# A change to a kernel

A Trainium2 kernel in raw Bass. Each change is traced through the code before it is run; then its result is given, and at the end why.

## The inputs

From the reference program:

~~~python
kernel_name = 'mk_seq_postln_d2_jaxref_r8_0048f4'
~~~

The reference program's inputs, by name, type and shape:

~~~text
L0_attn_x: float32 [2, 1024, 128]
L0_attn_w_q: float32 [128, 1024]
L0_attn_w_kv: float32 [128, 2048]
L0_attn_w_out: float32 [1024, 128]
L0_attn_b_out: float32 [128]
L0_attn_scale: float32 [1, 16, 1, 1]
L0_ffn_gate_w: float32 [8, 128]
L0_ffn_wg: float32 [8, 512, 128]
L0_ffn_wu: float32 [8, 512, 128]
L0_ffn_wd: float32 [8, 128, 512]
L1_attn_a_log: float32 [128, 16]
L1_attn_b: float32 [128, 16]
L1_attn_c: float32 [128, 16]
L1_attn_dt_w: float32 [128, 128]
L1_attn_dt_b: float32 [128]
L1_attn_conv_w: float32 [128, 1, 3]
L1_attn_conv_b: float32 [128]
L1_ffn_router_w: float32 [8, 128]
L1_ffn_w_fc: float32 [8, 512, 128]
L1_ffn_w_proj: float32 [8, 128, 512]
L1_ffn_shared_fc: float32 [512, 128]
L1_ffn_shared_proj: float32 [128, 512]
~~~

## The kernel

This version passes the check below. Parts that the changes do not touch are left out, as marked.

~~~python
import concourse.bass as bass
from concourse import mybir
from contextlib import ExitStack
F32 = mybir.dt.float32
F16 = mybir.dt.float16
BF16 = mybir.dt.bfloat16
U32 = mybir.dt.uint32
ALU = mybir.AluOpType
ACT = mybir.ActivationFunctionType
AX = mybir.AxisListType.X
P = 128
B, S, D = 2, 1024, 128
T = B * S
NT = T // P
H, DH = 16, 64
QKV = 3 * DH
E = 8
FF = 512
NC = FF // P
DS = 16
EPS = 1e-5
def high(ap):
    return ap.bitcast(BF16)
def wait(eng, sem, count):
    if not isinstance(count, int) or count > 0:
        eng.wait_ge(sem, count)
# ... lines 27 to 52 stand in the diff
    return TURN_AT[j]
def at_slot(place, s, n=PJ):
    return next((j for j in range(n) if place(j) == s), None)
def before(place, s, n=PJ):
    return sum(place(j) < s for j in range(n))
def turn_slot(u):
    return OUT_TURN_AT[u]
def out_slot(u):
    return OUT_AT[u]
def out_unit(s, place):
    for back in (0, 1):
        if (u := at_slot(place, s + 2 * SLOTS * back)) is not None:
            return back, u
    return None
def out_before(s, place):
    return before(place, s) + before(place, s + 2 * SLOTS) - PJ
# ... lines 69 to 77 left out
class Constants:
# ... lines 79 to 85 left out
    def sync(self, eng):
# ... lines 87 to 94 left out
        for b in range(B):
            eng.dma_start(t["xs"][b].rearrange("(j p) c -> p j c", p=P),
                          t["zero"][:, :].unsqueeze(1).to_broadcast([P, TILES, 2 * D])).then_inc(self.s_cleared, 16)
# ... lines 98 to 102 left out
    def gpsimd(self, eng):
# ... lines 104 to 110 left out
        eng.affine_select(out=t["tri16"][:, :], in_=t["ones16"][:, :], compare_op=ALU.is_gt, fill=0.0, base=0,
                          pattern=[[1, P]], channel_multiplier=-1).then_inc(self.s_made, 1)
        eng.wait_ge(self.s_made, 5)
        eng.tensor_scalar(t["starts"][:, :], t["iota"][:, 0:E], float(P), None, ALU.mult).then_inc(self.s_made, 1)
    def vector(self, eng):
        t, s_sum = self.t, self.s_sum
        eng.wait_ge(self.s_loaded, 16 * 9)
        eng.tensor_scalar(self.na[:, :], self.al[:, :], -1.0, None, ALU.mult).then_inc(s_sum, 1)
        eng.scalar_tensor_tensor(out=t["bc"][:, :], in0=self.bb[:, :], scalar=DT_RANGE, in1=self.cc[:, :], op0=ALU.mult,
                                 op1=ALU.mult).then_inc(s_sum, 1)
# ... lines 121 to 124 left out
        eng.tensor_tensor(self.na[:, :], self.mxa[:, :], self.ln[:, :], ALU.add).then_inc(s_sum, 1)
        eng.wait_ge(s_sum, 5)
        eng.tensor_scalar(t["A_step"][:, :], self.na[:, :], -DT_RANGE, None, ALU.mult).then_inc(s_sum, 1)
        eng.tensor_scalar(t["A_least"][:, :], self.na[:, :], -DT_MIN, None, ALU.mult).then_inc(s_sum, 1)
    def scalar(self, eng):
        eng.wait_ge(self.s_sum, 4)
        eng.activation(self.en[:, :], self.ab[:, :], ACT.Exp).then_inc(self.s_exp, 1)
        eng.wait_ge(self.s_exp, 1)
        eng.activation(self.ln[:, :], self.en[:, :], ACT.Ln, bias=1.0).then_inc(self.s_exp, 1)
def attention(nc, io, t):
    es = ExitStack()
    sem = Semaphores(nc, "at")
    def sb(name, shape, dt):
        return es.enter_context(nc.sbuf_tensor(name, shape, dt))
    def ps(name, shape, dt):
        return es.enter_context(nc.psum_tensor(name, shape, dt))
    with es:
        w_hi = sb("w_hi", [P, H * QKV], F16)
        w_lo = sb("w_lo", [P, H * QKV], F16)
        xT_hi = sb("xT_hi", [P, T], F16)
        xT_lo = sb("xT_lo", [P, T], F16)
        wo = sb("wo", [P, H // 2 * D], F32)
        esc = sb("esc", [P, H], F32)
        scl = sb("scl", [P, H], F32)
        cur_esc = sb("cur_esc", [P, 2], F32)
        cur_nesc = sb("cur_nesc", [P, 2], F32)
        raw = sb("raw", [P, 4, 4, QKV], F32)
        sq = sb("sq", [P, 2, 4, 2, DH], F32)
        ss = sb("ss", [P, 2, 4, 2], F32)
        rn = sb("rn", [P, 2, 4, 2], F32)
        nrm = sb("nrm", [P, 2, 4, 2, DH], F32)
        stk = sb("stk", [P, 4, 4, STK], F16)
        QK = sb("QK", [P, 2, 3, T], F16)
        V = sb("V", [P, 2, NT, VW], F16)
# ... lines 159 to 165 stand in the diff
        half = t["half"]
        bout = sb("bout", [P, D], F32)
        w_f32 = QK[:, 1, :, :].rearrange("p k t -> p (k t)").bitcast(F32)
        xT_f32 = Pr[:, 0:2, :, :].rearrange("p a b c -> p (a b c)")
        ss2 = sb("ss2", [P, 2, 4, 2], F32)
        wst = sb("wst", [P, 2 * FF], F32)
        SC = [ps(f"SC{i}", [P, KT, QW], F32) for i in range(2)]
        OP = [ps(f"OP{i}", [P, 512], F32) for i in range(2)]
        M0 = ps("M0", [P, 512], F32)
# ... lines 175 to 179 left out
        s_w_high = sem("s_w_high")
        s_w_low = sem("s_w_low")
        s_x_high = sem("s_x_high")
        s_x_low = sem("s_x_low")
        s_scales = sem("s_scales")
        s_head_scale = sem("s_head_scale")
# ... lines 186 to 192 stand in the diff
        s_projected = sem("s_projected")
        s_raw_read = sem("s_raw_read")
# ... lines 195 to 201 stand in the diff
        s_v_low = sem("s_v_low")
        s_qk_high = sem("s_qk_high")
        s_k_copied = sem("s_k_copied")
# ... lines 205 to 211 stand in the diff
        s_out_added = sem("s_out_added")
        s_residual = sem("s_residual")
        s_half = sem("s_half")
        s_up_loaded = sem("s_up_loaded")
        s_up_high = sem("s_up_high")
        s_up_low = sem("s_up_low")
        s_ident = sem("s_ident")
        s_turned_read_vector = sem("s_turned_read_vector")
        s_turned_read_scalar = sem("s_turned_read_scalar")
        constants = Constants(nc, t, io, sb, sem)
        block = es.enter_context(nc.Block())
# ... lines 223 to 233 stand in the diff
                    constants(eng)
        def projection_bank(h, j):
            return OP[0] if isinstance(h, int) and h == 0 and j % 2 else M0
# ... lines 237 to 243 stand in the diff
            return not (isinstance(i, int) and 2 * i + s // SLOTS >= H - 1)
        def started(i, back):
            return not (isinstance(i, int) and i - back < 0)
        def exists(i, back):
            return started(i, back) and not (ended(i) and not back)
        @block.sync
        def _(eng):
            for c in range(WCH):
                eng.dma_start(w_f32[:, chunk(c)], io["wqkv"][:, chunk(c)]).then_inc(s_w_loaded[c], 16)
                if c == 0:
# ... lines 254 to 256 left out
                    eng.dma_start(scl[:, :], io["scale"].partition_broadcast(P)).then_inc(s_loaded["scl"], 16)
# ... lines 258 to 262 left out
                wait(eng, s_up_low, 2 * i)
                eng.dma_start(wst[:, :], io["up0"][:, bass.ds(2 * FF * i, 2 * FF)]).then_inc(s_up_loaded, 16)
            load(0)
            with eng.Fori(1, H // 2 - 1) as i:
                load(i)
            load(H // 2 - 1)
# ... lines 269 to 280 stand in the diff
                    tile = 2 * j + r
                    out = projection_bank(h, j)[:, QKV * r:QKV * r + QKV]
                    hi, lo = xT_hi[:, P * tile:P * tile + P], xT_lo[:, P * tile:P * tile + P]
                    wh, wl = w_hi[:, bass.ds(QKV * h, QKV)], w_lo[:, bass.ds(QKV * h, QKV)]
                    eng.matmul(out, hi, wh, start=True, stop=False)
                    eng.matmul(out, hi, wl, start=False, stop=False)
                    mm = eng.matmul(out, lo, wh, start=False, stop=True)
                mm.then_inc(s_projected, 1)
            def transposes(h, j):
                g = j // 2
                wait(eng, s_qk_high, 4 * h + g + 1)
                wait(eng, s_k_copied, 4 * h + g + 1)
                wait(eng, s_qk_low, 4 * h + g + 1)
                m1 = M1[:, :].bitcast(F16)
                for kind in range(3):
                    at = (0, 2 * DH, 3 * DH)[kind]
                    for r in range(2):
                        mm = eng.transpose(m1[:, (2 * kind + r) * P:(2 * kind + r + 1) * P],
                                           stk[:, g, 2 * (j % 2) + r, at:at + P], ident16[:, :])
                mm.then_inc(s_turned, 1)
            def scores(i, s):
                n, h, b = 32 * i + s, 2 * i + s // SLOTS, s // SLOTS
# ... lines 303 to 310 stand in the diff
                    rhs = QK[:, b, 0, bat * S + q * QW:bat * S + q * QW + QW]
                    out = SC[s % 2][:, kt, :]
                    eng.matmul(out, QK[:, b, 1, key:key + P], rhs, start=True, stop=False)
                    mm = eng.matmul(out, QK[:, b, 2, key:key + P], rhs, start=False, stop=True)
                mm.then_inc(s_scores, 1)
            def av(i, s):
# ... lines 317 to 334 stand in the diff
                        eng.matmul(OP[u % 2][:, at:at + 129], hi, V[:, b, tile, 0:129],
                                   start=first, stop=False, skip_group_check=True)
                        mm = eng.matmul(OP[u % 2][:, at:at + 65], lo, V[:, b, tile, 0:65],
                                        start=False, stop=last, skip_group_check=True)
                mm.then_inc(s_av_products, 1)
            def out_transposes(i, u):
                wait(eng, s_outputs, 16 * i + 8 + u + 1)
# ... lines 342 to 344 left out
            def out_product(i, u):
                wait(eng, s_out_turned_read, 8 * i + u + 1)
# ... lines 347 to 350 left out
            def slot(i, s):
                h, sh = 2 * i + s // SLOTS, s % SLOTS
                pj, tp = before(proj_slot, sh), before(tp_slot, sh)
                if not prepares(i, s):
                    pj, tp = (0, 0) if ended(i) or s >= SLOTS else (pj, tp)
                nh = H if not prepares(i, s) else h + 1
                if isinstance(i, int) and i == 0 and s == SLOTS:
                    eng.wait_ge(s_w_low, WCH)
                if not ended(i):
                    scores(i, s)
                if s >= LAG and not ended(i):
                    av(i, s - LAG)
                elif s < LAG and started(i, 1):
                    av(i - 1, s + 2 * SLOTS - LAG)
                if (x := out_unit(s, turn_slot)) and exists(i, x[0]):
                    m1_free(nh, tp, i, s)
                    out_transposes(i - x[0], x[1])
                if (x := out_unit(s, out_slot)) and exists(i, x[0]):
                    if ended(i):
# ... lines 370 to 376 stand in the diff
                        m0_free(h + 1, j, i, s)
                        proj(h + 1, j)
                    if (j := at_slot(tp_slot, sh)) is not None:
                        m1_free(h + 1, j, i, s)
                        transposes(h + 1, j)
            eng.wait_ge(s_w_low, 1)
            eng.wait_ge(s_ident, 4)
            for j in range(PJ):
                eng.wait_ge(s_x_low, j // (PJ // 2) + 1)
                wait(eng, s_squares, j - 1)
                proj(0, j)
            for j in range(PJ):
                m1_free(0, j, 0, 0)
# ... lines 390 to 394 left out
        def _(eng):
            def read_proj(h, hb, j):
                J, G, g, b = 8 * h + j, 4 * h + j // 2, j // 2, j // 2 % 2
                r = 2 * (j % 2)
                wait(eng, s_projected, J + 1)
                if j % 2 == 0:
                    wait(eng, s_normalized, G - 3)
                    wait(eng, s_v_low, G - 3)
                    wait(eng, s_square_sums, G - 1)
                m0 = projection_bank(h, j)[:, 0:2 * QKV].rearrange("p (r c) -> p r c", r=2)
                eng.activation(raw[:, g, r:r + 2, :], m0, ACT.Copy).then_inc(s_raw_read, 1)
                eng.activation(sq[:, b, r:r + 2, :, :], m0[:, :, 0:2 * DH].rearrange("p r (k d) -> p r k d", k=2),
                               ACT.Square).then_inc(s_squares, 1)
            def high_values(h, hb, g):
                wait(eng, s_raw_read, 8 * h + 2 * g + 2)
                wait(eng, s_av_products, SLOTS * (h - 1))
                eng.activation(V[:, hb, 4 * g:4 * g + 4, 0:DH], raw[:, g, :, 2 * DH:QKV], ACT.Copy).then_inc(
                    s_v_high, 1)
            def read_transposes(h, hb, j):
                wait(eng, s_turned, 8 * h + j + 1)
                eng.activation(QK[:, hb, :, 2 * P * j:2 * P * j + 2 * P],
                               M1[:, :].bitcast(F16)[:, 0:6 * P].rearrange("p (k c) -> p k c", k=3),
                               ACT.Copy).then_inc(s_turned_read_scalar, 1)
            def read_out_transposes(i, u):
# ... lines 419 to 438 stand in the diff
                    eng.wait_ge(s_w_low, WCH)
                if not ended(i):
# ... lines 441 to 451 stand in the diff
                    high_up(i, UP_HIGH_AT.index(s))
            def high_up(i, c):
                wait(eng, s_up_loaded, 16 * i + 16)
                eng.activation(t["w0h"][:, bass.ds(2 * FF * i + FF * c, FF)], wst[:, FF * c:FF * c + FF],
                               ACT.Copy).then_inc(s_up_high, 1)
# ... lines 457 to 465 stand in the diff
                eng.wait_ge(s_x_loaded[m], 16)
                eng.activation(xT_hi[:, cs], xT_f32[:, cs], ACT.Copy).then_inc(s_x_high, 1)
            eng.wait_ge(s_loaded["scl"], 16)
            eng.activation(esc[:, :], scl[:, :], ACT.Exp).then_inc(s_scales, 1)
            for j in range(PJ):
# ... lines 471 to 473 left out
            for c in range(1, WCH):
                eng.wait_ge(s_w_loaded[c], 16)
                eng.activation(w_hi[:, chunk(c)], w_f32[:, chunk(c)], ACT.Copy).then_inc(s_w_high, 1)
            for j in range(1, PJ, 2):
                read_transposes(0, 0, j)
            eng.wait_ge(s_x_low, 2)
            heads(eng, slot, constants.scalar)
        @block.vector
        def _(eng):
            def square_sums(h, hb, g):
                G, b = 4 * h + g, g % 2
# ... lines 485 to 491 stand in the diff
                wait(eng, s_inverse_norms, G + 1)
                wait(eng, s_raw_read, 8 * h + 2 * g + 2)
                wait(eng, s_qk_high, G - 1)
                wait(eng, s_qk_low, G - 1)
                qk = raw[:, g, :, 0:2 * DH].rearrange("p t (k d) -> p t k d", k=2)
                eng.tensor_tensor(nrm[:, b, :, :, :], qk, rn[:, b, :, :].unsqueeze(3).to_broadcast([P, 4, 2, DH]),
                                  ALU.mult).then_inc(s_normalized, 1)
            def high_parts(h, hb, g):
                G, b = 4 * h + g, g % 2
                wait(eng, s_normalized, G + 1)
                wait(eng, s_turned, 8 * (h - 1) + 2 * g + 2)
                out = stk[:, g, :, 0:4 * DH].rearrange("p t (k x) -> p t k x", k=2)[:, :, :, 0:DH]
# ... lines 504 to 511 stand in the diff
                                M1[:, 0:3 * P].bitcast(U32).rearrange("p (k c) -> p k c", k=3)).then_inc(
                                    s_turned_read_vector, 1)
            def low_probs(i, s):
# ... lines 515 to 522 stand in the diff
                eng.tensor_tensor(w_lo[:, chunk(c)], w_f32[:, chunk(c)], w_hi[:, chunk(c)],
                                  ALU.subtract).then_inc(s_w_low, 1)
            def start_residual():
# ... lines 526 to 562 stand in the diff
                        start_residual()
                if (x := out_unit(s, out_slot)) and exists(i, x[0]):
                    if isinstance(i, int) and i < 2:
                        eng.wait_ge(s_residual, 1)
                    add_out(i - x[0], x[1])
                if prepares(i, s):
# ... lines 569 to 577 stand in the diff
                wait(eng, s_up_high, 2 * i + c + 1)
                at = bass.ds(2 * FF * i + FF * c, FF)
                eng.tensor_tensor(t["w0l"][:, at], wst[:, FF * c:FF * c + FF], t["w0h"][:, at],
                                  ALU.subtract).then_inc(s_up_low, 1)
            eng.memset(V[:, :, :, DH:DH + 1], 1.0).then_inc(s_ones, 1)
# ... lines 583 to 585 left out
            for m in range(2):
                cs = slice(S * m, S * m + S)
                eng.wait_ge(s_x_high, m + 1)
                eng.tensor_tensor(xT_lo[:, cs], xT_f32[:, cs], xT_hi[:, cs], ALU.subtract).then_inc(s_x_low, 1)
            eng.wait_ge(s_scales, 1)
            head_scale(0, 0)
            square_sums(0, 0, 0)
            for g in range(4):
                if g < 3:
                    square_sums(0, 0, g + 1)
                normalize(0, 0, g)
                high_parts(0, 0, g)
                copy_keys(0, 0, g)
                if g:
                    low_weights(g)
                    read_transposes(0, 0, 2 * (g - 1))
            read_transposes(0, 0, 6)
# ... lines 603 to 623 stand in the diff
                                      s_outputs, 1)
            def inverse_norms(h, hb, g):
                G, b = 4 * h + g, g % 2
# ... lines 627 to 637 stand in the diff
                wait(eng, s_v_high, G + 1)
                v = V[:, hb, 4 * g:4 * g + 4, :]
                eng.tensor_tensor(v[:, :, DH + 1:2 * DH + 1], raw[:, g, :, 2 * DH:QKV], v[:, :, 0:DH],
                                  ALU.subtract).then_inc(s_v_low, 1)
            def low_parts(h, hb, g):
                G, b = 4 * h + g, g % 2
                wait(eng, s_qk_high, G + 1)
                both = stk[:, g, :, 0:4 * DH].rearrange("p t (k x) -> p t k x", k=2)
# ... lines 646 to 660 stand in the diff
                    if s >= 4 and not ended(i):
                        divide(i, s - 4)
                    elif s < 4 and started(i, 1):
                        divide(i - 1, s + 2 * SLOTS - 4)
            for m in (t["ident16"], t["ident32"]):
                eng.memset(m[:, :], 0.0).then_inc(s_ident, 1)
            eng.memset(half[:, :], -0.5).then_inc(s_half, 1)
# ... lines 668 to 673 left out
            inverse_norms(0, 0, 0)
            for g in range(4):
                if g < 3:
                    inverse_norms(0, 0, g + 1)
# ... lines 678 to 698 left out
    for phase, first in enumerate((0, TILES, SPARSE_2, SPARSE_3)):
# ... lines 700 to 702 left out
def sorted_before(u):
    return sum(sorted_tile(v) is not None for v in range(u))
def shared_tile(u):
    for b, first in enumerate((SHARED_0, SHARED_1)):
# ... lines 707 to 709 left out
def shared_before(u):
    return sum(shared_tile(v) is not None for v in range(u))
def chunk_tiles(c):
    return slice(CHUNK * c, min(CHUNK * c + CHUNK, TILES))
def mixtures(nc, io, t, out):
    es = ExitStack()
    sem = Semaphores(nc, "mx")
    with es:
        def sb(name, shape, dt):
            return es.enter_context(nc.sbuf_tensor(name, shape, dt))
# ... lines 720 to 765 left out
        (s_stats, s_mv, s_ve, s_rstd, s_nmr, s_rows, s_turned, s_xT, s_xl, s_state_added) = (
# ... lines 767 to 792 left out
        def _(eng):
            def load(ph, c):
                J = TILES * ph
# ... lines 796 to 800 left out
            def store(ph, j):
                J = TILES * ph + j
                eng.wait_ge(s_down_read, J + 1)
                eng.dma_start(ys[ph % 2][P * j:P * j + P, :], yb[:, J % YR, :]).then_inc(s_y_stored[J % YR], 16)
            def store_out(b):
                n = 6 + b
                rows = out[b].rearrange("(t p) d -> p t d", p=P)
                for h in range(2):
                    eng.wait_ge(s_rows, TB * n + 4 * h + 4)
                    at = TB * b + 4 * h
                    eng.dma_start(rows[:, 4 * h:4 * h + 4, :], x[:, at:at + 4, :]).then_inc(s_out, 16)
# ... lines 812 to 834 left out
        def _(eng):
            def turn(l, b):
                n = 2 * l + b
                for h in range(2):
# ... lines 839 to 841 left out
                    elif l == 2:
# ... lines 843 to 845 left out
                    elif n:
# ... lines 847 to 850 left out
                    mm.then_inc(s_turned, 1)
# ... lines 852 to 858 left out
            def ranks(ph):
# ... lines 860 to 862 left out
                at = route_bank(ph)[:, TB * E:TB * E + (TB + 1) * E]
                n = (TB + 1) * E
                eng.matmul(at, t["tri16"][:, :], mask, start=True, stop=False, skip_group_check=True)
                for k in range(1, TB + 1):
                    mm = eng.matmul(at[:, E * k:n], t["ones16"][:, :], mask[:, 0:n - E * k], start=False, stop=k == TB,
                                    skip_group_check=True)
                mm.then_inc(s_ranks, 1)
            def sorted_turn(u):
                ph, j = sorted_tile(u)
                J = TILES * ph + j
# ... lines 873 to 893 left out
            def up_products(u):
# ... lines 895 to 899 left out
                else:
# ... lines 901 to 904 left out
                    xh, xlo = high(xT[:, cols])[:, 1::2], xl[:, cols]
# ... lines 906 to 910 left out
                for c in range(NC):
                    o = AB[u % 2][:, P * c:P * c + P]
                    at = bass.ds((2 - l) * first + P * c, P)
                    eng.matmul(o, wh[:, at], xh, start=True, stop=False)
                    eng.matmul(o, wh[:, at], xlo, start=False, stop=False)
                    mm = eng.matmul(o, wl[:, at], xh, start=False, stop=True)
                mm.then_inc(s_gate_products, 1)
                if l == 0:
                    wait(eng, s_hidden, u - 1)
                    for c in range(NC):
                        o = UB[u % 2][:, P * c:P * c + P]
                        at = bass.ds(2 * first + FF + P * c, P)
                        eng.matmul(o, wh[:, at], xh, start=True, stop=False)
                        eng.matmul(o, wh[:, at], xlo, start=False, stop=False)
                        mm = eng.matmul(o, wl[:, at], xh, start=False, stop=True)
# ... lines 926 to 1005 left out
        def _(eng):
            def rows(l, b):
                n = 2 * l + b
                for k in range(TB):
                    eng.wait_ge(s_nmr, 2 * n + k // 4 + 1)
                    xk = x[:, TB * b + k, :]
                    eng.activation(xk, xk, ACT.Identity, bias=nmr[:, b, k:k + 1], scale=rstd[:, b, k:k + 1]).then_inc(
                        s_rows, 1)
            def read(l, b):
                n = 2 * l + b
                for h in range(2):
                    eng.wait_ge(s_turned, 2 * n + h + 1)
                    at = b * S + 512 * h
                    eng.activation(xT[:, at:at + 512], turn_bank(l, b, h)[:, :], ACT.Copy).then_inc(s_xT, 1)
            def split_high(ph):
                l, b = ph // 2, ph % 2
                eng.wait_ge(s_rows, TB * (4 * l + b) + TB)
                eng.activation(split[:, b, :, 0:D], x[:, TB * b:TB * b + TB, :], ACT.Copy).then_inc(s_split_high, 1)
            def weights(ph):
                b = ph % 2
                eng.wait_ge(s_differences, ph + 1)
                eng.activation(ex[:, b, :], df[:, b, :], ACT.Exp).then_inc(s_exp, 1)
            def w1_high(e):
                eng.wait_ge(s_w1_loaded, 16)
                eng.activation(w1h[:, FF * e:FF * e + FF], stage[:, FF * e:FF * e + FF], ACT.Copy).then_inc(s_w1_high, 1)
            def sorted_read(u):
                J = sorted_before(u)
# ... lines 1033 to 1035 left out
                eng.activation(xgT[:, u % HR, :, :].rearrange("p m s -> p (m s)"), XB[:, :].bitcast(F16)[:, 0:2 * P],
                               ACT.Copy).then_inc(s_sorted_read, 1)
# ... lines 1038 to 1047 left out
            def down_read(u):
                J = sorted_before(u)
                eng.wait_ge(s_down_products, u + 1)
                wait(eng, s_y_stored[J % YR], 16 * (J // YR))
                eng.activation(yb[:, J % YR, :], DB[:, 0:D], ACT.Copy).then_inc(s_down_read, 1)
            def sigmoids(b):
                wait(eng, s_decays, DS * b)
                for h in range(2):
                    eng.wait_ge(s_step_products, 2 * b + h + 1)
                    eng.activation(sg[:, 512 * h:512 * h + 512], turn_bank(1, b, h)[:, :], ACT.Sigmoid,
                                   bias=t["dtb"][:, 0:1]).then_inc(s_sigmoids, 1)
            def decays(b, n):
# ... lines 1060 to 1062 left out
                eng.activation(ea[:, N % NEA, :], sg, ACT.Exp, bias=t["A_least"][:, n:n + 1],
                               scale=t["A_step"][:, n:n + 1]).then_inc(s_decays, 1)
# ... lines 1065 to 1121 left out
        def _(eng):
            def statistics(l, b, halves=range(2)):
                n = 2 * l + b
                for h in halves:
# ... lines 1126 to 1136 left out
                    eng.tensor_scalar(ve[:, b, 4 * h:4 * h + 4], mv[:, b, 4 * h:4 * h + 4, 1], EPS, None,
                                      ALU.add).then_inc(s_ve, 1)
            def shifts(l, b, halves=range(2)):
                n = 2 * l + b
                for h in halves:
                    hs = slice(4 * h, 4 * h + 4)
                    eng.wait_ge(s_rstd, 2 * n + h + 1)
                    eng.scalar_tensor_tensor(out=nmr[:, b, hs], in0=mv[:, b, hs, 0], scalar=-1.0, in1=rstd[:, b, hs],
                                             op0=ALU.mult, op1=ALU.mult).then_inc(s_nmr, 1)
            def split_low(ph):
                b = ph % 2
                eng.wait_ge(s_split_high, ph + 1)
                eng.tensor_tensor(split[:, b, :, D:2 * D], x[:, TB * b:TB * b + TB, :], split[:, b, :, 0:D],
                                  ALU.subtract).then_inc(s_split_low, 1)
            def choose(ph):
# ... lines 1152 to 1157 left out
                eng.tensor_tensor(df[:, b, :], mx[:, b, :, 1], mx[:, b, :, 0], ALU.subtract).then_inc(s_differences, 1)
# ... lines 1159 to 1164 left out
                iota = t["iota"][:, 0:E].unsqueeze(1).unsqueeze(1).to_broadcast([P, 2, TB, E])
                eng.tensor_tensor(hot[:, :, :, :], iota,
                                  ixf[:, b, :, :].unsqueeze(3).to_broadcast([P, 2, TB, E]),
                                  ALU.is_equal).then_inc(s_one_hot, 1)
                eng.wait_ge(s_one_hot, ph + 1)
                eng.tensor_tensor(t["mask"][:, b, 0:TB * E].rearrange("p (k e) -> p k e", e=E), hot[:, 0, :, :],
                                  hot[:, 1, :, :], ALU.add).then_inc(s_mask, 1)
            def probabilities(ph):
                b = ph % 2
                eng.wait_ge(s_exp, ph + 1)
                eng.tensor_scalar(e1[:, b, :], ex[:, b, :], 1.0, None, ALU.add).then_inc(s_denominator, 1)
                eng.wait_ge(s_denominator, ph + 1)
                eng.reciprocal(pk[:, b, 0, :], e1[:, b, :]).then_inc(s_first_weight, 1)
                eng.wait_ge(s_first_weight, ph + 1)
                eng.tensor_tensor(pk[:, b, 1, :], ex[:, b, :], pk[:, b, 0, :], ALU.mult).then_inc(s_second_weight, 1)
            def place(ph):
# ... lines 1181 to 1185 left out
                eng.tensor_tensor(over[:, :, :], count.unsqueeze(2).to_broadcast([P, E, E]),
                                  t["starts"][:, :].unsqueeze(1).to_broadcast([P, E, E]), ALU.is_gt).then_inc(s_over, 1)
                eng.wait_ge(s_over, ph + 1)
                eng.tensor_reduce(tiles[:, :], over[:, :, :], AX, ALU.add).then_inc(s_tile_counts, 1)
                eng.wait_ge(s_tile_counts, ph + 1)
                eng.tensor_tensor_scan(cum[:, :], t["ones"][:, :], tiles[:, :], 0.0, ALU.mult,
                                       ALU.add).then_inc(s_tile_ends, 1)
                eng.wait_ge(s_tile_ends, ph + 1)
                eng.tensor_tensor(base[:, :], cum[:, :], tiles[:, :], ALU.subtract).then_inc(s_bases, 1)
                eng.wait_ge(s_bases, ph + 1)
                eng.scalar_tensor_tensor(out=pos[:, :, :], in0=base[:, :].unsqueeze(1).to_broadcast([P, TB, E]),
                                         scalar=float(P), in1=rank, op0=ALU.mult, op1=ALU.add).then_inc(s_positions, 1)
                eng.wait_ge(s_positions, ph + 1)
                eng.tensor_tensor(prod[:, :, :, :], hot[:, :, :, :],
                                  pos[:, :, :].unsqueeze(1).to_broadcast([P, 2, TB, E]), ALU.mult).then_inc(
                                      s_products, 1)
                eng.wait_ge(s_products, ph + 1)
                eng.tensor_reduce(slot_values[:, :, :], prod[:, :, :, :], AX, ALU.add).then_inc(s_slot_values, 1)
                eng.wait_ge(s_slot_values, ph + 1)
                eng.tensor_copy(slots[:, b, :, :], slot_values[:, :, :]).then_inc(s_slots, 1)
                eng.tensor_tensor(past[:, :, :], cum[0:1, :].unsqueeze(1).to_broadcast([1, TILES, E]),
                                  t["iota"][0:1, 0:TILES].unsqueeze(2).to_broadcast([1, TILES, E]),
                                  ALU.is_le).then_inc(s_past, 1)
                eng.wait_ge(s_past, ph + 1)
                eng.tensor_reduce(owner[:, :], past[:, :, :], AX, ALU.add).then_inc(s_owners, 1)
                eng.wait_ge(s_owners, ph + 1)
                eng.tensor_scalar(at_w[:, b, :], owner[:, :], float(E - 1), float(FF), ALU.min,
                                  ALU.mult).then_inc(s_weight_offsets, 1)
            def w1_low(e):
                eng.wait_ge(s_w1_high, e + 1)
                es_ = slice(FF * e, FF * e + FF)
                eng.tensor_tensor(w1l[:, es_], stage[:, es_], w1h[:, es_], ALU.subtract).then_inc(s_w1_low, 1)
            def diagonal(n):
                eng.tensor_scalar(diag[:, n, :], t["ident32"][:, :], t["bc"][:, n:n + 1], None, ALU.mult).then_inc(
                    s_diag, 1)
            def hidden(u):
# ... lines 1222 to 1224 left out
                eng.tensor_tensor(hid[:, u % HR, :], act[:, u % 2, :], UB[u % 2][:, :], ALU.mult).then_inc(s_hidden, 1)
            def add_shared(u):
# ... lines 1227 to 1229 left out
                eng.tensor_tensor(xk, xk, DB[:, 0:D], ALU.add).then_inc(s_shared_added, 1)
            def combine(ph, h):
# ... lines 1232 to 1235 left out
                for k in range(2):
                    for i in range(4 * h, 4 * h + 4):
# ... lines 1238 to 1240 left out
                        eng.scalar_tensor_tensor(out=xi, in0=yg[:, k, i, :], scalar=pk[:, b, k, i:i + 1], in1=xi,
                                                 op0=ALU.mult, op1=ALU.add).then_inc(s_combined, 1)
# ... lines 1243 to 1246 left out
            def add_states(b):
                wait(eng, s_state_products, DS * b + DS)
                for h in range(2):
                    at = TB * b + 4 * h
                    eng.tensor_tensor(x[:, at:at + 4, :], x[:, at:at + 4, :],
                                      YB[h][:, :].rearrange("p (r c) -> p r c", r=4), ALU.add).then_inc(
                                          s_state_added, 1)
            def low(b):
                for h in range(2):
                    eng.wait_ge(s_xT, 2 * (4 + b) + h + 1)
                    at = slice(b * S + 512 * h, b * S + 512 * h + 512)
                    eng.tensor_tensor(xl[:, at], xT[:, at], high(xT[:, at])[:, 1::2], ALU.subtract).then_inc(s_xl, 1)
            def convolve(b):
                xs = xT[:, b * S:b * S + S]
                eng.wait_ge(s_xT, 2 * (2 + b) + 2)
                eng.tensor_scalar(xf, xs, t["cvw"][:, 1:2], t["cvb"][:, 0:1], ALU.mult, ALU.add).then_inc(
                    s_convolved, 1)
                eng.wait_ge(s_convolved, 3 * b + 1)
                eng.scalar_tensor_tensor(out=xf[:, 1:S], in0=xs[:, 0:S - 1], scalar=t["cvw"][:, 0:1], in1=xf[:, 1:S],
                                         op0=ALU.mult, op1=ALU.add).then_inc(s_convolved, 1)
                eng.wait_ge(s_convolved, 3 * b + 2)
                eng.scalar_tensor_tensor(out=xf[:, 0:S - 1], in0=xs[:, 1:S], scalar=t["cvw"][:, 2:3],
                                         in1=xf[:, 0:S - 1], op0=ALU.mult, op1=ALU.add).then_inc(s_convolved, 1)
            def step_inputs(b):
# ... lines 1271 to 1273 left out
                eng.scalar_tensor_tensor(out=us, in0=sg, scalar=DT_MIN / DT_RANGE, in1=xf, op0=ALU.add,
                                         op1=ALU.mult).then_inc(s_step_inputs, 1)
            def scan(b, n):
# ... lines 1277 to 1280 left out
                eng.tensor_tensor_scan(st[:, N % HR, :], ea[:, N % NEA, :], us, 0.0, ALU.mult, ALU.add).then_inc(
# ... lines 1282 to 1294 left out
            for u in range(SHARED_0):
# ... lines 1296 to 1298 left out
                elif u < E + 1 + DS // 2:
# ... lines 1300 to 1345 left out
        def _(eng):
            def inverse_deviations(l, b):
                n = 2 * l + b
                for h in range(2):
                    hs = slice(4 * h, 4 * h + 4)
                    eng.wait_ge(s_ve, 2 * n + h + 1)
                    eng.tensor_tensor(rstd[:, b, hs], ve[:, b, hs], t["half"][:, 0:1].to_broadcast([P, 4]),
                                      ALU.pow).then_inc(s_rstd, 1)
            def scatter(ph, first=None):
# ... lines 1355 to 1357 left out
                for k in range(2):
                    for i in range(TB):
                        if first is not None:
# ... lines 1361 to 1364 left out
            def gather(ph, first=None):
# ... lines 1366 to 1369 left out
                for m in range(2 * TB):
                    h, k, i = m // TB, m % TB // 4, m // TB * 4 + m % 4
                    if first is not None:
# ... lines 1373 to 1394 left out
def program(nc, io, out):
    ctx = ExitStack()
    with ctx:
        def sb(name, shape, dt):
            return ctx.enter_context(nc.sbuf_tensor(name, shape, dt))
        t = {
# ... lines 1401 to 1407 left out
            "half": sb("half", [P, 1], F32),
# ... lines 1409 to 1428 left out
def layout(inputs):
# ... lines 1430 to 1432 left out
    wq = a["L0_attn_w_q"].reshape(D, H, DH)
    wkv = a["L0_attn_w_kv"].reshape(D, 2, H, DH)
# ... lines 1435 to 1440 left out
    named = {
        "x": x,
        "xT": x.T,
        "wqkv": np.concatenate([wq, wkv[:, 0], wkv[:, 1]], axis=2).reshape(D, H * QKV),
        "wout": a["L0_attn_w_out"].reshape(H // 2, P, D).transpose(1, 0, 2).reshape(P, H // 2 * D),
        "b_out": a["L0_attn_b_out"],
        "scale": a["L0_attn_scale"].reshape(H),
# ... lines 1448 to 1473 left out
~~~

## The check

Each version is built for the chip and then run in the instruction-level simulator with its race detector on. The run must end, and the outputs must be finite and agree with the reference within bounds. A version can fail by a data race, a semaphore race, a deadlock, NaN or inf, wrong values, a read of memory that it has not written, or a refusal by the build. The simulator fills memory that was never written with NaN and refuses most reads of bytes that still belong to an earlier tile.

## Change 1, to the kernel above

~~~diff
--- before.py
+++ after.py
@@ -27,26 +27,23 @@
 SLOTS = 16
 QW = 256
 KT = 4
-PB = 4
-LAG = 2
+PB = 5
+LAG = 3
 PJ = 8
 VW = 130
 STK = 5 * DH
 WCH = 4
 TAIL = 32
 RESIDUAL_AT = 14
-POOL_LO = (9, 13)
 GROUP_AT = (0, 3, 5, 7)
-SUM_AT = (1, 4, 6, 10)
-NORM_AT = (3, 6, 9, 11)
-TURN_AT = (6, 7, 9, 10, 11, 12, 13, 14)
-OUT_TURN_AT = (31, 32, 33, 34, 35, 36, 37, 40)
-OUT_AT = (42, 43, 45, 46, 58, 59, 61, 63)
+SUM_AT = (1, 4, 6, 8)
+VALUE_AT = (1, 4, 9, 15)
+NORM_AT = (4, 6, 8, 10)
+TURN_AT = (6, 8, 9, 10, 11, 12, 13, 14)
+OUT_TURN_AT = (24, 26, 31, 33, 35, 36, 38, 40)
+OUT_AT = (41, 43, 44, 46, 57, 58, 60, 61)
 UP_HIGH_AT = (18, 26)
 UP_LOW_AT = (20, 28)
-def low_count(i, s, pool):
-    mine = [k for k in range(SLOTS) if (k in POOL_LO) == pool]
-    return 2 * len(mine) * i + s // SLOTS * len(mine) + sum(k <= s % SLOTS for k in mine)
 def proj_slot(j):
     return GROUP_AT[j // 2] + j % 2
 def tp_slot(j):
@@ -159,7 +156,6 @@
         Pr = sb("Pr", [P, PB, KT, QW], F32)
         Pl = sb("Pl", [P, PB, KT, QW], F16)
         rden = sb("rden", [P, 4, 2], F32)
-        Or = sb("Or", [P, 4, 258], F32)
         osum = sb("osum", [P, 2, 2, DH], F32)
         Ob = sb("Ob", [P, NT, 2 * DH], F32)
         OT = sb("OT", [P, PJ, 2, P], F32)
@@ -186,7 +182,6 @@
         s_scores = sem("s_scores")
         s_exps = sem("s_exps")
         s_low_probs = sem("s_low_probs")
-        s_low_probs_pool = sem("s_low_probs_pool")
         s_av_products = sem("s_av_products")
         s_av_read = sem("s_av_read")
         s_inverse_sums = sem("s_inverse_sums")
@@ -195,7 +190,6 @@
         s_squares = sem("s_squares")
         s_square_sums = sem("s_square_sums")
         s_clamped = sem("s_clamped")
-        s_powers = sem("s_powers")
         s_inverse_norms = sem("s_inverse_norms")
         s_normalized = sem("s_normalized")
         s_v_high = sem("s_v_high")
@@ -205,7 +199,6 @@
         s_qk_low = sem("s_qk_low")
         s_turned = sem("s_turned")
         s_outputs = sem("s_outputs")
-        s_output_sums = sem("s_output_sums")
         s_out_turned = sem("s_out_turned")
         s_out_turned_read = sem("s_out_turned_read")
         s_out_product = sem("s_out_product")
@@ -223,11 +216,9 @@
         def heads(eng, emit, constants=None):
             for s in range(2 * SLOTS):
                 emit(0, s)
-            with eng.Fori(1, H // 2 - 1) as i:
+            for i in range(1, H // 2):
                 for s in range(2 * SLOTS):
                     emit(i, s)
-            for s in range(2 * SLOTS):
-                emit(H // 2 - 1, s)
             for s in range(TAIL):
                 emit(H // 2, s)
                 if s == SLOTS // 2 and constants:
@@ -237,7 +228,7 @@
         def chunk(c):
             return slice(c * H * QKV // WCH, (c + 1) * H * QKV // WCH)
         def out_bank(i, u):
-            return SC[0][:, 0, :] if isinstance(i, int) and i == H // 2 - 1 and u % 2 else M0[:, 0:2 * P]
+            return SC[0][:, 0, :] if isinstance(i, int) and i == H // 2 - 1 and u % 2 else M0[:, 2 * P * (u % 2):2 * P * (u % 2) + 2 * P]
         def ended(i):
             return isinstance(i, int) and i == H // 2
         def prepares(i, s):
@@ -269,12 +260,12 @@
         @block.tensor
         def _(eng):
             ident16, ident32 = t["ident16"], t["ident32"]
-            def m0_free(h, j, i, s):
+            def m0_free(h, j, i, s, halves=2):
                 wait(eng, s_squares, 8 * h + j)
-                wait(eng, s_out_added, 8 * i + out_before(s, out_slot))
+                wait(eng, s_out_added, 8 * i + out_before(s, out_slot) - 2 + halves)
             def m1_free(h, j, i, s):
-                wait(eng, s_turned_read_vector, 4 * h + (j + 1) // 2)
-                wait(eng, s_turned_read_scalar, 4 * h + j // 2)
+                wait(eng, s_turned_read_vector, 4 if h else (j + 1) // 2)
+                wait(eng, s_turned_read_scalar, 8 * h - 4 + j if h else j // 2)
                 wait(eng, s_out_turned_read, 8 * i + out_before(s, turn_slot))
             def proj(h, j):
                 for r in range(2):
@@ -303,8 +294,8 @@
                 s %= SLOTS
                 bat, q, kh = s // 8, s % 8 // 2, s % 2
                 if s == 0:
-                    wait(eng, s_turned_read_vector, 4 * h + 4)
-                    wait(eng, s_turned_read_scalar, 4 * h + 4)
+                    wait(eng, s_turned_read_vector, 4)
+                    wait(eng, s_turned_read_scalar, 8 * h + 4)
                 wait(eng, s_exps, n - 1)
                 for kt in range(KT):
                     key = bat * S + (kh * KT + kt) * P
@@ -317,18 +308,18 @@
                 n, h, b = 32 * i + s, 2 * i + s // SLOTS, s // SLOTS
                 s %= SLOTS
                 bat, kh, u = s // 8, s % 2, s // 2
-                pool = s in POOL_LO
-                wait(eng, s_low_probs_pool if pool else s_low_probs, low_count(i, s + SLOTS * b, pool))
+                wait(eng, s_low_probs, n + 1)
                 if s == 0:
                     wait(eng, s_v_high, 4 * h + 4)
                     wait(eng, s_v_low, 4 * h + 4)
                 if kh == 0:
+                    wait(eng, s_inverse_sums, 16 * i + 8 * b + u - 1)
                     wait(eng, s_av_read, 16 * i + 8 * b + u - 1)
                 for kt in range(KT):
                     tile = bat * 8 + kh * KT + kt
                     for r in range(2):
-                        hi = high(Pr[:, s % PB, kt, P * r:P * r + P])[:, 1::2]
-                        lo = Pl[:, s % PB, kt, P * r:P * r + P]
+                        hi = high(Pr[:, n % PB, kt, P * r:P * r + P])[:, 1::2]
+                        lo = Pl[:, n % PB, kt, P * r:P * r + P]
                         at = 129 * r
                         first = kh == 0 and kt == 0 and r == 0
                         last = kh == 1 and kt == KT - 1 and r == 1
@@ -370,7 +361,7 @@
                         wait(eng, s_exps, 2 * SLOTS * (H // 2))
                         wait(eng, s_out_added, 8 * i + out_before(s, out_slot) - 1)
                     else:
-                        m0_free(nh, pj, i, s)
+                        m0_free(nh, pj, i, s, 1)
                     out_product(i - x[0], x[1])
                 if prepares(i, s):
                     if (j := at_slot(proj_slot, sh)) is not None:
@@ -419,20 +410,15 @@
                 wait(eng, s_out_turned, 8 * i + u + 1)
                 eng.activation(OT[:, u, :, :], M1[:, 0:2 * P].rearrange("p (r c) -> p r c", r=2), ACT.Copy).then_inc(
                     s_out_turned_read, 1)
-            def read_out(i, s):
-                b, u = s // SLOTS, s % SLOTS // 2
-                m = 16 * i + 8 * b + u
-                wait(eng, s_av_products, 2 * m + 2)
-                wait(eng, s_outputs, m - 3)
-                eng.activation(Or[:, u % 4, :], OP[u % 2][:, 0:258], ACT.Copy).then_inc(s_av_read, 1)
             def exps(i, s):
                 n, b = 32 * i + s, s // SLOTS
                 if s % SLOTS == 0:
                     wait(eng, s_head_scale, 4 * i + 2 * b + 2)
                 wait(eng, s_scores, n + 1)
                 wait(eng, s_av_products, n - PB + 1)
-                eng.activation(Pr[:, s % PB, :, :], SC[s % 2][:, :, :], ACT.Exp,
-                               bias=cur_nesc[:, b:b + 1]).then_inc(s_exps, 1)
+                eng.activation(Pr[:, n % PB, :, :], SC[s % 2][:, :, :], ACT.Exp,
+                               bias=cur_nesc[:, b:b + 1],
+                               scale=cur_esc[:, b:b + 1]).then_inc(s_exps, 1)
             def slot(i, s):
                 h, sh = 2 * i + s // SLOTS, s % SLOTS
                 if isinstance(i, int) and i == 0 and s == TURN_AT[0]:
@@ -441,11 +427,6 @@
                     exps(i, s)
                 if (x := out_unit(s, turn_slot)) and exists(i, x[0]):
                     read_out_transposes(i - x[0], x[1])
-                if s % 2 == 0:
-                    if s >= 4 and not ended(i):
-                        read_out(i, s - 4)
-                    elif s < 4 and started(i, 1):
-                        read_out(i - 1, s + 2 * SLOTS - 4)
                 if prepares(i, s):
                     prepare(h + 1, (s // SLOTS + 1) % 2, sh)
                 if s in UP_HIGH_AT and not ended(i):
@@ -457,9 +438,9 @@
             def prepare(h, hb, s):
                 if (j := at_slot(proj_slot, s)) is not None:
                     read_proj(h, hb, j)
-                if (g := at_slot(SUM_AT.__getitem__, s, 4)) is not None:
+                if (g := at_slot(VALUE_AT.__getitem__, s, 4)) is not None:
                     high_values(h, hb, g)
-                if (j := at_slot(tp_slot, s)) is not None and j % 2:
+                if (j := at_slot(tp_slot, s)) is not None:
                     read_transposes(h, hb, j)
             for m in range(2):
                 cs = slice(S * m, S * m + S)
@@ -485,7 +466,7 @@
                 wait(eng, s_squares, 8 * h + 2 * g + 2)
                 eng.tensor_reduce(ss[:, b, :, :], sq[:, b, :, :, :], AX, ALU.add).then_inc(s_square_sums, 1)
                 wait(eng, s_square_sums, G + 1)
-                wait(eng, s_powers, G - 1)
+                wait(eng, s_inverse_norms, G - 1)
                 eng.tensor_scalar(ss2[:, b, :, :], ss[:, b, :, :], 1e-24, None, ALU.max).then_inc(s_clamped, 1)
             def normalize(h, hb, g):
                 G, b = 4 * h + g, g % 2
@@ -504,8 +485,8 @@
                 eng.tensor_copy(out, nrm[:, b, :, :, :]).then_inc(s_qk_high, 1)
             def copy_keys(h, hb, g):
                 G, b = 4 * h + g, g % 2
-                wait(eng, s_qk_high, G + 1)
-                eng.tensor_copy(stk[:, g, :, 4 * DH:5 * DH], stk[:, g, :, 2 * DH:3 * DH]).then_inc(s_k_copied, 1)
+                wait(eng, s_turned, 8 * (h - 1) + 2 * g + 2)
+                eng.tensor_copy(stk[:, g, :, 4 * DH:5 * DH], nrm[:, b, :, 1, :]).then_inc(s_k_copied, 1)
             def read_transposes(h, hb, j):
                 wait(eng, s_turned, 8 * h + j + 1)
                 eng.tensor_copy(QK[:, hb, :, 2 * P * j:2 * P * j + 2 * P].bitcast(U32),
@@ -515,8 +496,8 @@
                 n = 32 * i + s
                 wait(eng, s_exps, n + 1)
                 wait(eng, s_av_products, n - PB + 1)
-                pr = Pr[:, s % PB, :, :].rearrange("p a b -> p (a b)")
-                eng.tensor_tensor(Pl[:, s % PB, :, :].rearrange("p a b -> p (a b)"), pr, high(pr)[:, 1::2],
+                pr = Pr[:, n % PB, :, :].rearrange("p a b -> p (a b)")
+                eng.tensor_tensor(Pl[:, n % PB, :, :].rearrange("p a b -> p (a b)"), pr, high(pr)[:, 1::2],
                                   ALU.subtract).then_inc(s_low_probs, 1)
             def low_weights(c):
                 eng.wait_ge(s_w_high, c + 1)
@@ -526,37 +507,36 @@
                 eng.wait_ge(s_loaded["x"], 32)
                 eng.tensor_tensor(t["x"][:, :, :], t["x"][:, :, :],
                                   bout[:, :].unsqueeze(1).to_broadcast([P, NT, D]), ALU.add).then_inc(s_residual, 1)
-            def inverse_sums(i, s):
+            def read_out(i, s):
                 b, u = s // SLOTS, s % SLOTS // 2
                 m = 16 * i + 8 * b + u
-                wait(eng, s_av_read, m + 1)
-                wait(eng, s_outputs, m - 3)
-                eng.reciprocal(rden[:, u % 4, :], Or[:, u % 4, DH:DH + 130:129]).then_inc(s_inverse_sums, 1)
+                wait(eng, s_av_products, 2 * m + 2)
+                wait(eng, s_outputs, m - 1)
+                eng.reciprocal(rden[:, u % 4, :], OP[u % 2][:, DH:DH + 130:129]).then_inc(s_inverse_sums, 1)
+                o = OP[u % 2][:, 0:258].rearrange("p (r c) -> p r c", r=2)
+                eng.tensor_tensor(osum[:, u % 2, :, :], o[:, :, 0:DH], o[:, :, DH + 1:], ALU.add).then_inc(s_av_read, 1)
             def add_out(i, u):
                 wait(eng, s_out_product, 8 * i + u + 1)
                 acc = t["x"][:, 2 * u:2 * u + 2, :]
                 eng.tensor_tensor(acc, acc, out_bank(i, u).rearrange("p (r c) -> p r c", r=2),
                                   ALU.add).then_inc(s_out_added, 1)
             def head_scale(b, h):
-                wait(eng, s_inverse_norms, 4 * (h - 1))
                 wait(eng, s_exps, SLOTS * (h - 1))
                 eng.tensor_copy(cur_esc[:, b:b + 1], esc[:, bass.ds(h, 1)]).then_inc(s_head_scale, 1)
                 eng.tensor_scalar(cur_nesc[:, b:b + 1], esc[:, bass.ds(h, 1)], -1.0, None, ALU.mult).then_inc(
                     s_head_scale, 1)
             def prepare(h, hb, s):
-                if (j := at_slot(tp_slot, s)) is not None and j % 2 == 0:
-                    read_transposes(h, hb, j)
                 if s == 0:
                     head_scale(hb, h)
-                if (g := at_slot(SUM_AT.__getitem__, s, 4)) is not None:
-                    square_sums(h, hb, g)
                 if (g := at_slot(NORM_AT.__getitem__, s, 4)) is not None:
                     normalize(h, hb, g)
                     high_parts(h, hb, g)
                     copy_keys(h, hb, g)
+                if (g := at_slot(SUM_AT.__getitem__, s, 4)) is not None:
+                    square_sums(h, hb, g)
             def slot(i, s):
                 h, sh = 2 * i + s // SLOTS, s % SLOTS
-                if not ended(i) and sh not in POOL_LO:
+                if not ended(i):
                     low_probs(i, s)
                 if isinstance(i, int) and i == 0:
                     if s == RESIDUAL_AT:
@@ -569,9 +549,9 @@
                     prepare(h + 1, (s // SLOTS + 1) % 2, sh)
                 if s % 2 == 0:
                     if s >= 4 and not ended(i):
-                        inverse_sums(i, s - 4)
+                        read_out(i, s - 4)
                     elif s < 4 and started(i, 1):
-                        inverse_sums(i - 1, s + 2 * SLOTS - 4)
+                        read_out(i - 1, s + 2 * SLOTS - 4)
                 if s in UP_LOW_AT and not ended(i):
                     low_up(i, UP_LOW_AT.index(s))
             def low_up(i, c):
@@ -603,21 +583,10 @@
             heads(eng, slot, constants.vector)
         @block.gpsimd
         def _(eng):
-            def low_probs(i, s):
-                n = 32 * i + s
-                wait(eng, s_exps, n + 1)
-                wait(eng, s_av_products, n - PB + 1)
-                pr = Pr[:, s % PB, :, :].rearrange("p a b -> p (a b)")
-                eng.tensor_tensor(Pl[:, s % PB, :, :].rearrange("p a b -> p (a b)"), pr, high(pr)[:, 1::2],
-                                  ALU.subtract).then_inc(s_low_probs_pool, 1)
             def divide(i, s):
                 b, u = s // SLOTS, s % SLOTS // 2
                 m = 16 * i + 8 * b + u
                 wait(eng, s_av_read, m + 1)
-                o = Or[:, u % 4, :].rearrange("p (r c) -> p r c", r=2)
-                eng.tensor_tensor(osum[:, u % 2, :, :], o[:, :, 0:DH], o[:, :, DH + 1:], ALU.add).then_inc(
-                    s_output_sums, 1)
-                wait(eng, s_output_sums, m + 1)
                 wait(eng, s_inverse_sums, m + 1)
                 eng.tensor_tensor(Ob[:, 2 * u:2 * u + 2, DH * b:DH * b + DH], osum[:, u % 2, :, :],
                                   rden[:, u % 4, :].unsqueeze(2).to_broadcast([P, 2, DH]), ALU.mult).then_inc(
@@ -627,11 +596,7 @@
                 wait(eng, s_clamped, G + 1)
                 wait(eng, s_normalized, G - 1)
                 eng.tensor_tensor(rn[:, b, :, :], ss2[:, b, :, :],
-                                  half[:, 0:1].unsqueeze(2).to_broadcast([P, 4, 2]), ALU.pow).then_inc(s_powers, 1)
-                wait(eng, s_powers, G + 1)
-                wait(eng, s_head_scale, 2 * h + 1)
-                eng.tensor_tensor(rn[:, b, :, 0], rn[:, b, :, 0],
-                                  cur_esc[:, hb:hb + 1].to_broadcast([P, 4]), ALU.mult).then_inc(s_inverse_norms, 1)
+                                  half[:, 0:1].unsqueeze(2).to_broadcast([P, 4, 2]), ALU.pow).then_inc(s_inverse_norms, 1)
             def low_values(h, hb, g):
                 G, b = 4 * h + g, g % 2
                 wait(eng, s_raw_read, 8 * h + 2 * g + 2)
@@ -646,15 +611,14 @@
                 eng.tensor_tensor(both[:, :, :, DH:2 * DH], nrm[:, b, :, :, :], both[:, :, :, 0:DH],
                                   ALU.subtract).then_inc(s_qk_low, 1)
             def prepare(h, hb, s):
-                if (g := at_slot(SUM_AT.__getitem__, s, 4)) is not None:
-                    inverse_norms(h, hb, g)
+                if (g := at_slot(VALUE_AT.__getitem__, s, 4)) is not None:
                     low_values(h, hb, g)
                 if (g := at_slot(NORM_AT.__getitem__, s, 4)) is not None:
                     low_parts(h, hb, g)
+                if (g := at_slot(SUM_AT.__getitem__, s, 4)) is not None:
+                    inverse_norms(h, hb, g)
             def slot(i, s):
                 h, sh = 2 * i + s // SLOTS, s % SLOTS
-                if not ended(i) and sh in POOL_LO:
-                    low_probs(i, s)
                 if prepares(i, s):
                     prepare(h + 1, (s // SLOTS + 1) % 2, sh)
                 if s % 2 == 0:
~~~

### Trace

1. Hunks in order:
 - Constants: PB 4→5, LAG 2→3, POOL_LO and low_count removed; new VALUE_AT, SUM_AT, NORM_AT, TURN_AT, OUT_TURN_AT, OUT_AT.
 - Or and three semaphores (`s_low_probs_pool`, `s_powers`, `s_output_sums`) removed.
 - heads: Fori becomes a Python range.
 - out_bank: M0 split into two halves by u%2.
 - PE: m0_free gets `halves`; m1_free and scores get new counts; av waits on `s_low_probs` and indexes by `n % PB`; out_product uses halves=1.
 - Scalar: read_out removed; exps gets `scale=cur_esc`; high_values moves to VALUE_AT; it reads all turned tiles.
 - Vector: square_sums waits on s_inverse_norms; copy_keys reads nrm; read_out reads OP directly; head_scale loses a wait; prepare is reordered.
 - Pool: low_probs, the osum add and the esc multiply are removed; prepare is reordered.

2. Space. Pr grows by KT·QW·4 = 4096 B and Pl by 2048 B; Or gave back 4·258·4 = 4128 B. Net growth is 2016 B. The total cannot be formed from the printed lines.

3. Ring Pr/Pl. Does n % 5 hold? exps and low_probs wait `s_av_products, n - PB + 1` = n-4, so av(n-5), the last user of the slot, is finished. av waits `s_low_probs, n + 1`, and Vector now makes every low part. For n=5 the wait is 1: av(0) done. Closed.

4. OP and osum. read_out waits for products 2m+2, then reads OP through the reciprocal and the add. The next av into OP[u%2] waits for both `s_inverse_sums` and `s_av_read` at m-1, covering unit m-2. osum[u%2] is rewritten after `s_outputs, m - 1`, so divide(m-2) is done. divide waits on both inputs. Each instruction has only one PSUM tensor in the reciprocal, but the add takes both inputs from OP: `eng.tensor_tensor(osum[...], o[:, :, 0:DH], o[:, :, DH + 1:], ALU.add)`. The PSUM page of the Trainium skill says a VectorE instruction may take at most one tensor input from PSUM; with two, the second reads as zeros, with no error. On the chip the low V part would be lost from the output sum. The check is a simulator run after a build; the Trainium skill does not say that the build refuses this. It stays a candidate fault.

5. exps scale and norms. Previously q carried esc through rn; now rn is plain and exps computes exp(esc·score − esc), the same value. cur_esc is rewritten after `s_exps, SLOTS * (h - 1)`, which finishes head h-2, the last reader of that column. exps waits for head_scale 4i+2b+2. ss2 is rewritten after inverse norm G-1 counts, covering G-2. Closed.

6. copy_keys reads nrm[b] after high_parts has waited `s_normalized, G + 1` on the same engine, and waits for the old stk to be turned. nrm[b] is rewritten two groups later on the same in-order queue, past other completed waits. Closed.

7. m1_free counts. Head 0: Vector reads j=0,2,4,6 and Scalar reads 1,3,5,7, so 4 each. Head h≥1: before tile j Scalar has 4+8(h-1)+j = 8h-4+j. Matches. scores at head h waits 8h+4, which is all of head h. Closed.

8. LAG against read_out. Vector slot s waits for av(s-3), issued in PE slot s. PE reaches it needing low_probs(s-3) and exps(s-2), both earlier. Transposes j=0..7 at 6,8,9,10,11,12,13,14 need groups normalized at 4,6,8,10: each earlier. high_values at slot 1 waits for the previous head's last av, in PE slot 2; that needs exps through slot 0 only. No cycle is found.

9. M1 sharing. Turned-tile slots modulo 32 are 6,8,9..14 and 22,24,25..30. OUT_TURN_AT modulo 32 is 24,26,31,1,3,4,6,8. The sets meet at 24, 26, 6 and 8. The old sets were 6,7,9..14,22,23,25..30 against 31,0,1,2,3,4,5,8, with no shared slot. Does m1_free cover a shared slot?
 At i=0, s=24 the PE first runs `m1_free(nh, tp, i, s)` and `out_transposes(0, 0)`, whose result Scalar reads as `M1[:, 0:2 * P]`. The same slot then has h=1, sh=8, j=1: `m1_free(h + 1, j, i, s)`, then `transposes(2, 1)`.
 The second m1_free waits s_out_turned_read at 8·0 + out_before(24). before(24)=0 because the comparison is `place(j) < s`, and before(56)=8, minus 8, gives 0. The wait is for 0 and is skipped. The unit just put in M1 is not counted.

10. Can another wait cover it? transposes(2,1) waits for s_qk_high, s_k_copied and s_qk_low at 9: group 0, made in slot 20. m1_free waits for Vector 4 and Scalar 8·2-4+1 = 13, the read of j=0 in slot 22. Neither follows Scalar's `read_out_transposes(0, 0)`, issued in slot 24 after exps(24). scores(24) asks only for exps through slot 22, and av(21) only for Vector's and exps' older results. No edge runs from that read to the second write.
 The write covers f16 columns 0..767 of M1, i.e. F32 columns 0..383, overlapping the read of 0..255. The PE finishes scores(24) before Scalar can begin exps(24), and can reach the transposes while Scalar is still on that Exp. The left-out body of out_transposes precedes the second write, but Scalar's read needs s_out_turned, raised by that body itself, so a wait there for its own read ahead of that increment would never be met. The race is real.

11. M0 halves. Unit 1 is in slot 11 of i=1: m0_free(...,1) waits s_out_added 8·1 + (0+1-8) - 1 = 0. So unit 0, which Vector adds in its slot 9, may still be being read from M0[:,0:256] while PE writes M0[:,256:512]. av(8) there needs low_probs(8) and read_out from Vector slot 8, both before the add; out_turned_read is Scalar's. Both halves lie in one 2 KiB bank. The Trainium skill's PSUM page says any two engines on one bank and quadrant collide, even at disjoint columns. This second hazard comes in pass i=1, later than step 9.

12. Projection against out_product: OUT_AT modulo 32 is 9,11,12,14,25,26,28,29 and the projections use 0,1,3..8 and 16,17,19..24. No shared slot, and proj keeps halves=2. Closed.

13. Weighing. Step 9 is met first, at i=0, s=24: PE overwrites M1 with nothing ordering it after Scalar's read, on every schedule. Step 11 adds a bank conflict from i=1. Step 4's two-PSUM-input add is a chip hazard, whose refusal by the build is possible but not supported. The forecast is a data race on M1.

Verdict before the run: it fails with a data race (chance of passing: 4 in 100).

### Result

The version was refused by the build.

~~~text
AssertionError: tensor_tensor: in0 and in1 cannot both be in PSUM; an instruction reads at most one non-scalar input from PSUM (copy one to SBUF first)
  line 583, in _: heads(eng, slot, constants.vector)
  line 218, in heads: emit(0, s)
  line 552, in slot: read_out(i, s - 4)
  line 517, in read_out: eng.tensor_tensor(osum[:, u % 2, :, :], o[:, :, 0:DH], o[:, :, DH + 1:], ALU.add).then_inc(s_av_read, 1)
~~~

## Trying a fix

Step 4 found it: line 517's `tensor_tensor` in `read_out` gives `in0` and `in1` both from `OP`. A copy into `osum`, a wait, then an add with one PSUM input cures it. Steps 9 to 11 found two hidden orderings on `M1` and `M0`, mended too.

~~~diff
--- before.py
+++ after.py
@@ -200,4 +200,5 @@
         s_turned = sem("s_turned")
         s_outputs = sem("s_outputs")
+        s_output_sums = sem("s_output_sums")
         s_out_turned = sem("s_out_turned")
         s_out_turned_read = sem("s_out_turned_read")
@@ -362,5 +363,5 @@
                         wait(eng, s_out_added, 8 * i + out_before(s, out_slot) - 1)
                     else:
-                        m0_free(nh, pj, i, s, 1)
+                        m0_free(nh, pj, i, s)
                     out_product(i - x[0], x[1])
                 if prepares(i, s):
@@ -369,5 +370,5 @@
                         proj(h + 1, j)
                     if (j := at_slot(tp_slot, sh)) is not None:
-                        m1_free(h + 1, j, i, s)
+                        m1_free(h + 1, j, i, s + 1)
                         transposes(h + 1, j)
             eng.wait_ge(s_w_low, 1)
@@ -515,5 +516,8 @@
                 eng.reciprocal(rden[:, u % 4, :], OP[u % 2][:, DH:DH + 130:129]).then_inc(s_inverse_sums, 1)
                 o = OP[u % 2][:, 0:258].rearrange("p (r c) -> p r c", r=2)
-                eng.tensor_tensor(osum[:, u % 2, :, :], o[:, :, 0:DH], o[:, :, DH + 1:], ALU.add).then_inc(s_av_read, 1)
+                eng.tensor_copy(osum[:, u % 2, :, :], o[:, :, 0:DH]).then_inc(s_output_sums, 1)
+                wait(eng, s_output_sums, m + 1)
+                eng.tensor_tensor(osum[:, u % 2, :, :], osum[:, u % 2, :, :], o[:, :, DH + 1:],
+                                  ALU.add).then_inc(s_av_read, 1)
             def add_out(i, u):
                 wait(eng, s_out_product, 8 * i + u + 1)
~~~

The add now has one PSUM input, and `s_output_sums` at m+1 orders it after the copy. At i=0, s=24 the second `M1` write waits for `s_out_turned_read` 1; the read it needs precedes Scalar's own turned read, so no cycle arises. `out_product` waits for every earlier add. No SBUF is added and one semaphore returns. The unprinted space total and a fault in left-out lines remain the main risks. Chance of passing: 73 in 100.

The patched version passed the check.

The run confirms that the build accepts one PSUM input and that the check passes; the patched version was not run on a chip. The add is cured, at the price of one copy and one wait. The `M1` and `M0` hunks were not tested alone. "`out_product` waits for every earlier add" is false in the tail, where the wait stays one short. Elsewhere it gives up the `M0` halves' overlap. Moving the clashing `OUT_TURN_AT` slots might also serve `M1`, but no run tried it.

## Why change 1 failed

The deciding rule is that a VectorE instruction takes at most one non-scalar input from PSUM. It stands in the build's message, and the Trainium skill's PSUM page states the same limit.

Before the change, Scalar's Copy of `OP[u % 2][:, 0:258]` into the SBUF tensor `Or` protected this sum, and Pool added two views of `Or`. The change deleted `Or` and that copy.

On a chip. The build refuses this version, so no program exists and nothing reaches a chip.

The trace in hindsight. Step 4 found the line and the rule, then left it as "a candidate fault". Step 13 ranked it below the race, with the refusal "not supported". The check's own text lists "a refusal by the build" among the ways to fail, and a refusal precedes any simulated access. The illegal operand is present on every build, so it had to rank first.

Step 9's `M1` reuse at i = 0, s = 24 recounts correctly (wait count 0) and is likely a real second fault, but no run tested it alone. In the patched version, `m1_free(h + 1, j, i, s + 1)` counts `out_before(25)` = 1 and so waits for that read.

Step 11's wait of 0 also recounts; the shared bank is a likely fault, again not run alone. The patched version keeps the two halves of `M0` and, before the tail pass, waits for every earlier add. In the tail the wait stays one short, and there odd units use `SC[0]`.

To carry over. Whenever a VectorE instruction reads PSUM, as it may once a change deletes an SBUF staging copy, count its non-scalar PSUM inputs. Two of them in one `tensor_tensor` are a build refusal, which ranks ahead of any race in the same version.
